# A change to a kernel

A Trainium2 kernel in raw Bass. Each change is traced through the code before it is run; then its result is given, and at the end why.

## The inputs

From the reference program:

~~~python
kernel_name = 'mk_decoder_preln_d1_seqx_r4_f0cea7'
~~~

The reference program's inputs, by name, type and shape:

~~~text
x: float32 [4, 1024, 256]
ctx_768: float32 [4, 77, 192]
L0_attn_W_in: float32 [1088, 256]
L0_attn_dw_weight: float32 [512, 4]
L0_attn_dw_bias: float32 [512]
L0_attn_W_bc: float32 [4096, 512]
L0_attn_W_out: float32 [256, 512]
L0_attn_skip: float32 [512]
L0_attn_A_log: float32 [32, 32]
L0_attn_dt_bias: float32 [32]
L0_xattn_wq: float32 [256, 256]
L0_xattn_bq: float32 [256]
L0_xattn_wk: float32 [192, 256]
L0_xattn_bk: float32 [256]
L0_xattn_wv: float32 [192, 256]
L0_xattn_bv: float32 [256]
L0_xattn_wo: float32 [256, 256]
L0_xattn_bo: float32 [256]
L0_ffn_sW1: float32 [1, 256, 1024]
L0_ffn_sb1: float32 [1, 1024]
L0_ffn_sW2: float32 [1, 1024, 256]
L0_ffn_sb2: float32 [1, 256]
L0_ffn_rW1: float32 [15, 256, 512]
L0_ffn_rb1: float32 [15, 512]
L0_ffn_rW2: float32 [15, 512, 256]
L0_ffn_rb2: float32 [15, 256]
L0_ffn_gW: float32 [256, 15]
L0_ffn_gb: float32 [15]
~~~

## The kernel

This version passes the check below. Parts that the changes do not touch are left out, as marked.

~~~python
from contextlib import ExitStack
import numpy as np
import concourse.bass as bass
# ... lines 4 to 9 stand in the diff
P = 128
B, T, DM = 4, 1024, 256
NTOK = B * T
DI, H, N, DH = 512, 32, 32, 16
KCONV = 4
L = 64
CH = 4
UT = CH * L
NU = NTOK // UT
TT = UT // P
NT = NTOK // P
UPB = T // UT
G, J = 8, 4
# ... lines 23 to 25 left out
class Signal:
    def __init__(self, sem, per):
        self.sem, self.per = sem, per
    def wait(self, eng, u, k):
        eng.wait_ge(self.sem, k if u is None else u * self.per + k)
def constants():
    c = {}
    c["ident"] = np.eye(P, dtype=np.float32)
    jn = np.arange(P) // N
    c["sel4"] = (jn[:, None] == np.arange(J)[None]).astype(np.float32)
    c["blockd"] = (jn[:, None] == (np.arange(J * DH) // DH)[None]).astype(np.float32)
    h = np.arange(64) % H
    c["selh"] = (h[:, None, None] == (np.arange(G)[:, None] * J + jn[None])[None]).astype(np.float32)
    c["causal"] = (np.arange(L)[None] >= (np.arange(P) % L)[:, None]).astype(np.float32)
    r = np.ones((P, 2 * CH * L), np.float32)
    r[:, ::L] = 0
    c["resetm"] = r
    c["contm"] = np.tile((np.arange(NU) % UPB != 0).astype(np.float32)[None], (P, 1))
# ... lines 44 to 49 stand in the diff
PA = PT // P
PBANKS = 5
SV, SW = 16.0, 64.0
PRING = [("xT", 0), ("xT", 1)] + [("val", m) for m in range(4)] + [("par",)]
PRING += [("gate", a) for a in range(PA)] + [("vt", a) for a in range(PA)]
PIDX = {k: i for i, k in enumerate(PRING)}
assert len(PRING) % PBANKS == 0
def projections(nc, d, x, st):
    with ExitStack() as ctx:
        def sb(name, shape, dt=F32):
            return ctx.enter_context(nc.sbuf_tensor("p_" + name, shape, dt))
        def ps(name, shape):
            return ctx.enter_context(nc.psum_tensor("pp_" + name, shape, F32))
        def sem(name):
            return ctx.enter_context(nc.semaphore("p_" + name))
        ident = sb("ident", [P, P])
# ... lines 66 to 71 left out
        mv = sb("mv", [P, NT, 2])
        std = sb("std", [P, NT])
        rstd = sb("rstd", [P, NT])
        xn = sb("xn", [P, 2, PA, DM])
        xnt = sb("xnt", [P, 2, PT])
# ... lines 77 to 86 left out
        w_loaded = sem("w_loaded")
        NW = 4
# ... lines 89 to 93 left out
        xn_ready = Signal(sem("xn_ready"), 1)
# ... lines 95 to 104 left out
        stored = [Signal(sem(f"stored{i}"), 16 * 4) for i in range(2)]
        w_in = sem("w_in")
# ... lines 107 to 120 left out
        block = ctx.enter_context(nc.Block())
        @block.sync
        def _(sp):
            sp.dma_start(xt[:], x.rearrange("(n p) m -> p n m", p=P)).then_inc(x_in, 16)
            for dst, src in ((ident[:], d["ident"]), (win[:], d["W_in"].rearrange("(k p) o -> p k o", p=P)),
                             (convw[:], d["dw_weight"].rearrange("(k p) c -> p k c", p=P)),
                             (convb[:], d["conv_bias"])):
                sp.dma_start(dst, src).then_inc(w_loaded, 16)
            def body(u, par, i):
                raw_ready.wait(sp, u, 1)
                for q in range(2):
                    sp.dma_start(st["raw"][q, bass.ds(i, 1), :, par * PT:(par + 1) * PT].rearrange("a h t -> h (a t)"),
                                 rawp[q * H:(q + 1) * H, :]).then_inc(raw_out.sem, 16)
                sg_ready.wait(sp, u, PA)
                sp.dma_start(st["sg"].rearrange("(u a p) m -> u p a m", a=PA, p=P)[u], sg[:, par]) \
                    .then_inc(stored[par].sem, 16)
                vtok_ready.wait(sp, u, 2 * PA)
                sp.dma_start(st["vtok"].rearrange("(u a p) m -> u p a m", a=PA, p=P)[u], vtok[:, par]) \
                    .then_inc(stored[par].sem, 16)
                vlo_ready.wait(sp, u, 1)
                for v in range(2):
                    sp.dma_start(st["vhl"][2 * u + v], vhl[:, par, :, :, v * UT:(v + 1) * UT]) \
                        .then_inc(stored[par].sem, 16)
            passes(sp, body)
            for s in stored:
                sp.wait_ge(s.sem, 64 * (NPASS // 2) + 64)
            sp.wait_ge(raw_out.sem, 32 * NPASS + 32)
        @block.tensor
        def _(pe):
            pe.wait_ge(w_loaded, 16 * NW)
            def body(u, par, i):
# ... lines 152 to 159 left out
                xn_ready.wait(pe, u, 1)
# ... lines 161 to 192 left out
        def _(act):
# ... lines 194 to 201 left out
            def body(u, par, i):
# ... lines 203 to 227 left out
        def _(pool):
            for i in range(DI // P):
                pool.dma_start(wf[:], wv[i]).then_inc(w_in, 16)
                pool.wait_ge(w_in, 16 * i + 16)
                nc.gpsimd.tensor_scalar(whl[:, 0], wf[:], SW, None, ALU.mult).then_inc(whi_ready, 1)
                pool.wait_ge(whi_ready, 2 * i + 1)
                nc.gpsimd.tensor_scalar(wf[:], wf[:], SW, None, ALU.mult).then_inc(whi_ready, 1)
                pool.wait_ge(whi_ready, 2 * i + 2)
                nc.gpsimd.tensor_tensor(whl[:, 1], wf[:], whl[:, 0], ALU.subtract).then_inc(wlo_ready, 1)
                pool.wait_ge(wlo_ready, i + 1)
                pool.dma_start(wov[i], whl[:]).then_inc(w_out, 16)
                pool.wait_ge(w_out, 16 * i + 16)
        @block.vector
        def _(dve):
# ... lines 242 to 257 left out
            def body(u, par, i):
                dve.sem_clear(step)
                chain = [0]
                def link(ins):
                    chain[0] += 1
                    ins.then_inc(step, 1)
                    dve.wait_ge(step, chain[0])
# ... lines 265 to 289 left out
def parameters(nc, d, st):
    with ExitStack() as ctx:
        def sb(name, shape):
            return ctx.enter_context(nc.sbuf_tensor("q_" + name, shape, F32))
        def sem(name):
            return ctx.enter_context(nc.semaphore("q_" + name))
        NC = T // L
        ident = sb("ident", [P, P])
# ... lines 298 to 300 left out
        ones = sb("ones", [P, T])
# ... lines 302 to 312 left out
        stored = sem("stored")
        step = sem("step")
        block = ctx.enter_context(nc.Block())
        @block.sync
        def _(sp):
            sp.dma_start(ident[:], d["ident"]).then_inc(loaded, 16)
            sp.dma_start(dtb[:], d["dt_bias_b"]).then_inc(loaded, 16)
            for q in range(2):
                sp.dma_start(raw[:, q, :], st["raw"][q].rearrange("b h t -> (b h) t")).then_inc(loaded, 16)
            sp.wait_ge(q_ready, 1)
            for b in range(B):
                r = slice(b * H, (b + 1) * H)
                us = slice(b * UPB, (b + 1) * UPB)
                for q in range(4):
                    sp.dma_start(st["q4"][us, q].rearrange("c h t -> h c t"),
                                 q4[r, q].rearrange("h (c t) -> h c t", c=UPB)).then_inc(stored, 16)
                sp.dma_start(st["qend"][us].rearrange("u h c -> h u c"),
                             qx[r].rearrange("h (u c) -> h u c", u=UPB)).then_inc(stored, 16)
            sp.wait_ge(pts_ready, 6)
            sp.dma_start(st["ptok"].rearrange("(b c) p q a h -> p (b c) (q a h)", b=B),
                         pts[:].rearrange("p b c q a h -> p (b c) (q a h)")).then_inc(stored, 16)
            sp.wait_ge(stored, 16 * (5 * B + 1))
        @block.tensor
        def _(pe):
            pe.wait_ge(loaded, 64)
            pe.wait_ge(q_ready, 1)
            for q in range(3):
                for n in range(8):
                    mm = pe.transpose(tp[:, 2 * q + n // 4, n % 4, :], qd[:, q, n * P:(n + 1) * P], ident[:])
                    if n % 4 == 3:
                        mm.then_inc(t_full, 1)
        @block.scalar
        def _(act):
            act.wait_ge(loaded, 64)
            nc.scalar.activation(raw[:, 0, :], raw[:, 0, :], ACT.Exp, bias=dtb[:, 0:1]).then_inc(act_ready, 1)
            nc.scalar.activation(raw[:, 1, :], raw[:, 1, :], ACT.Tanh, scale=0.5).then_inc(act_ready, 1)
            for q in range(3):
                for half in range(2):
                    act.wait_ge(t_full, 2 * q + half + 1)
                    for a in range(TT):
                        ins = nc.scalar.copy(
                            pts[:, :, 2 * half:2 * half + 2, q, a, :],
                            tp[:, 2 * q + half, a::TT, :].rearrange("p c (b h) -> p b c h", b=B))
                    ins.then_inc(pts_ready, 1)
        @block.vector
        def _(dve):
            V = nc.vector
            chain = [0]
            def link(ins):
                chain[0] += 1
                ins.then_inc(step, 1)
                dve.wait_ge(step, chain[0])
# ... lines 365 to 405 left out
def mixer(nc, d, st, x, x1):
    with ExitStack() as ctx:
        def sb(name, shape, dt=F32):
            return ctx.enter_context(nc.sbuf_tensor(name, shape, dt))
        def ps(name, shape):
            return ctx.enter_context(nc.psum_tensor(name, shape, F32))
        def sem(name):
            return ctx.enter_context(nc.semaphore(name))
        ident = sb("ident", [P, P])
# ... lines 415 to 472 left out
        yp_bank = ps("yp", [P, 512])
        ssp = ssp_bank[:, 0:G * TT * 2 * J].rearrange("p (g a v j) -> p g a v j", g=G, a=TT, v=2)
        yp = yp_bank[:, 0:TT * J * DH].rearrange("p (a e) -> p a e", a=TT)
        kp = ps("kp", [P, 4, 512])
        w_loaded = sem("w_loaded")
        NW = 12
# ... lines 479 to 506 left out
        h_ready = Signal(sem("h_ready"), 4 * CH + 1)
# ... lines 508 to 532 left out
        block = ctx.enter_context(nc.Block())
# ... lines 534 to 593 left out
        def _(pe):
# ... lines 595 to 733 left out
        def _(act):
# ... lines 735 to 738 left out
            def coefs(o, g):
                for q in range(2):
                    src = o[:, q * UT:(q + 1) * UT].rearrange("p (c t) -> p c t", c=CH)
                    dst = coef[:, :, q, g * CH:(g + 1) * CH].rearrange("p t c -> p c t")
# ... lines 743 to 749 left out
            with act.Fori(0, NU) as u:
# ... lines 751 to 767 left out
                for s in range(G + 2):
# ... lines 769 to 774 left out
                    if s >= 2:
# ... lines 776 to 779 left out
                        for odd in range(2):
                            o = take(("G", g, odd))
                            for j in range(J):
                                r = slice(N * j, N * j + N)
                                src = o[r, 0:TT * 2 * J * DH].rearrange("p (a v e) -> p a v e", a=TT, v=2)
# ... lines 785 to 812 left out
        def _(pool):
# ... lines 814 to 864 left out
        def _(dve):
            chain = [0]
            def link(ins):
                chain[0] += 1
                ins.then_inc(step, 1)
                dve.wait_ge(step, chain[0])
# ... lines 871 to 881 left out
            with dve.Fori(0, NU) as u:
# ... lines 883 to 913 left out
                def input_side(g):
# ... lines 915 to 920 left out
                    V.tensor_tensor(bt[:, g, 1, :], m2[:, 0, :], m1[:, 0, :], ALU.subtract).then_inc(bt_ready.sem, 1)
                    bt_ready.wait(dve, u, g + 1)
                for s in range(G + 1):
# ... lines 924 to 933 left out
                    if s % 2 == 1:
# ... lines 935 to 937 left out
                        V.tensor_tensor_scan(pi, resetm[:], pi, 0.0, ALU.mult, ALU.add).then_inc(scan_ready.sem, 1)
# ... lines 939 to 954 left out
                def output_side(g):
# ... lines 956 to 964 left out
                    V.tensor_tensor(ct[:, g % 3], ct[:, g % 3], m2[:], ALU.add).then_inc(ct_ready.sem, 1)
                    ct_ready.wait(dve, u, g + 1)
                def mask(g):
                    k_ready.wait(dve, u, g + 1)
                    if g == 0:
                        h_ready.wait(dve, u, h_ready.per)
# ... lines 971 to 992 left out
                o_ready.wait(dve, u, TT)
                V.tensor_tensor(x1s[:], kp[:, 0:TT, 0:DM], x1s[:], ALU.add).then_inc(x1_ready.sem, 1)
def attention(nc, d, x, x1):
    st = {k: nc.dram_tensor(k + "_scratch", shape, dt).ap() for k, shape, dt in (
        ("raw", (2, B, H, T), F32), ("sg", (NTOK, DI), F32), ("vtok", (NTOK, DI), F32),
        ("vhl", (NU, P, 2, 4, UT), F16), ("whl", (P, 2, 4, H * 4 * N), F16),
        ("q4", (NU, 4, H, UT), F32), ("qend", (NU, H, CH), F32), ("ptok", (NU, P, 3, TT, H), F32))}
    projections(nc, d, x, st)
    parameters(nc, d, st)
    mixer(nc, d, st, x, x1)
# ... lines 1003 to 1009 stand in the diff
    for s in range(XT + 3):
        if 1 <= s <= XT:
            tiles.append(("O", s - 1))
        if 2 <= s <= XT + 1:
            tiles.append(("oT", s - 2))
        if s >= 3:
            tiles.append(("out", s - 3))
    return tiles
XRING = cross_ring()
XIDX = {k: i for i, k in enumerate(XRING)}
assert len(XRING) % 2 == 0
def cross_attention(nc, d, x1, xres):
    with ExitStack() as ctx:
        def sb(name, shape):
            return ctx.enter_context(nc.sbuf_tensor("x_" + name, shape, F32))
        def ps(name, shape):
            return ctx.enter_context(nc.psum_tensor("xp_" + name, shape, F32))
        def sem(name):
            return ctx.enter_context(nc.semaphore("x_" + name))
        ident = sb("ident", [P, P])
        parity = sb("parity", [P, 2])
        ones = sb("ones", [1, P])
# ... lines 1032 to 1048 left out
        mv = sb("mv", [P, XT, 2])
        std = sb("std", [P, XT])
        rstd = sb("rstd", [P, XT])
        xn = sb("xn", [P, XT, DM])
        xnt = sb("xnt", [P, 2, T])
        qt = sb("qt", [P, 2, T])
        mx = sb("mx", [P, 2, 4, 4])
# ... lines 1056 to 1063 left out
        w_loaded = sem("w_loaded")
        NW = 13
        eps_ready = sem("eps_ready")
# ... lines 1067 to 1072 left out
        rstd_ready = Signal(sem("rstd_ready"), 1)
        xn_ready = Signal(sem("xn_ready"), XT)
# ... lines 1075 to 1095 left out
        block = ctx.enter_context(nc.Block())
        @block.sync
        def _(sp):
            for dst, src in (
                    (ident[:], d["ident"]), (parity[:], d["parity"]), (ones[:], d["onesrow"]),
                    (wq[:], d["wq"].rearrange("(k p) o -> p k o", p=P)),
                    (wo[:], d["wo"].rearrange("(k p) o -> p k o", p=P)),
                    (wka[:], d["wk"][0:P]), (wkb[:], d["wk"][P:DC]), (wva[:], d["wv"][0:P]), (wvb[:], d["wv"][P:DC]),
                    (bq[:], d["bq"]), (bk[:], d["bk"]), (bv[:], d["bv"]), (bo[:], d["bo"])):
                sp.dma_start(dst, src).then_inc(w_loaded, 16)
            sp.sem_inc(kv_taken.sem, 1)
            with sp.Fori(0, B) as b:
                kv_taken.wait(sp, b, 1)
                sp.dma_start(xres[:, bass.ds(b * XT, XT), :], x1v[:, bass.ds(b * XT, XT), :]).then_inc(x_in.sem, 16)
                sp.dma_start(ca[:], d["ctxT"][bass.ds(b, 1), 0:P].rearrange("a p s -> p (a s)")).then_inc(c_in.sem, 16)
                sp.dma_start(cb[:], d["ctxT"][bass.ds(b, 1), P:DC].rearrange("a p s -> p (a s)")) \
                    .then_inc(c_in.sem, 16)
        @block.tensor
        def _(pe):
            pe.wait_ge(w_loaded, 16 * NW)
            pe.wait_ge(eps_ready, 2)
            with pe.Fori(0, B) as b:
# ... lines 1118 to 1133 left out
                pe.matmul(o[0:SK, 0:DM], ones[:, 0:SK], bv[:], start=False, stop=True).then_inc(ring_full.sem, 1)
# ... lines 1135 to 1153 left out
                for s in range(XT + 3):
# ... lines 1155 to 1189 left out
                    if s >= 3:
# ... lines 1191 to 1195 left out
                        pe.matmul(o[:, 0:DM], ones[:], bo[:], start=False, stop=True).then_inc(ring_full.sem, 1)
                x2_ready.wait(pe, b, XT)
        @block.scalar
        def _(act):
            act.wait_ge(w_loaded, 16 * NW)
            act.wait_ge(eps_ready, 2)
            with act.Fori(0, B) as b:
# ... lines 1203 to 1207 left out
                for m in range(2):
                    nc.scalar.activation(kraw[:, m, :], o[:, m * SK:(m + 1) * SK], ACT.Identity,
                                         bias=bk[:, m:m + 1]).then_inc(kraw_ready.sem, 1)
# ... lines 1211 to 1214 left out
                nc.scalar.activation(std[:], mv[:, :, 1], ACT.Sqrt, bias=epsln[:, 0:1]).then_inc(std_ready.sem, 1)
# ... lines 1216 to 1224 left out
                for s in range(XT + 2):
                    if 1 <= s <= XT:
                        i = s - 1
                        for q in range(4):
# ... lines 1229 to 1231 left out
                            nc.scalar.activation(pt[:, i % 2, 4 * q:4 * q + 4, :],
                                                 ptp[0:SK, q % 2, :].rearrange("p (h t) -> p h t", h=4),
                                                 ACT.Exp, scale=DQ ** -0.5).then_inc(pt_ready.sem, 1)
# ... lines 1235 to 1240 left out
        def _(dve):
            V = nc.vector
            V.memset(epsln[:], EPS_LN).then_inc(eps_ready, 1)
            V.memset(va[:], 1.0).then_inc(eps_ready, 1)
            dve.wait_ge(w_loaded, 16 * NW)
            with dve.Fori(0, B) as b:
# ... lines 1247 to 1256 left out
                V.reciprocal(rstd[:], std[:]).then_inc(rstd_ready.sem, 1)
                rstd_ready.wait(dve, b, 1)
                for i in range(XT):
                    V.tensor_scalar(xn[:, i, :], xres[:, bass.ds(b * XT + i, 1), :].rearrange("p a m -> p (a m)"),
                                    mv[:, i, 0:1], rstd[:, i:i + 1], ALU.subtract, ALU.mult).then_inc(xn_ready.sem, 1)
# ... lines 1262 to 1265 left out
                for s in range(XT + 3):
                    if s < XT:
                        s_full.wait(dve, b, s + 1)
                        sc = sp_[:, :, 0:4 * SK].rearrange("p r (q k) -> p r q k", q=4)
                        V.tensor_reduce(mx[:, s % 2], sc, AX.X, ALU.max).then_inc(mx_ready.sem, 1)
# ... lines 1271 to 1274 left out
                    if 1 <= s <= XT:
# ... lines 1276 to 1278 left out
                        V.reciprocal(rec[:], o[:, :, DQ]).then_inc(rec_ready.sem, 1)
                        rec_ready.wait(dve, b, i + 1)
                        V.tensor_tensor(osb[:, i % 2].rearrange("p (h e) -> p h e", h=16), o[:, :, 0:DQ],
                                        rec[:].unsqueeze(2).broadcast_to([P, 16, DQ]), ALU.mult) \
                            .then_inc(o_ready.sem, 1)
                    if s >= 3:
                        i = s - 3
                        ring_full.wait(dve, b, XIDX[("out", i)] + 1)
                        xr = xres[:, bass.ds(b * XT + i, 1), :].rearrange("p a m -> p (a m)")
                        V.tensor_tensor(xr, ring[:, XIDX[("out", i)] % 2, 0:DM], xr, ALU.add).then_inc(x2_ready.sem, 1)
        @block.gpsimd
        def _(pool):
# ... lines 1291 to 1345 stand in the diff
        b2_full = sem("b2_full")
        w_in = [sem(f"w_in{i}") for i in range(2)]
        h_full = sem("h_full")
# ... lines 1349 to 1360 stand in the diff
            def load(e, par):
                sp.dma_start(w1[:, par], d["W1"][bass.ds(e, 1)].rearrange("a (k p) f -> p (a k) f", p=P)) \
                    .then_inc(w_in[par], 16)
# ... lines 1364 to 1385 stand in the diff
            for i in range(NT):
                pe.wait_ge(xn_ready, i + 1)
# ... lines 1388 to 1394 stand in the diff
                if i >= 2:
                    pe.wait_ge(lg_ready, i - 1)
                o = yp[:, i % 2, 0:NE]
# ... lines 1398 to 1409 stand in the diff
                        pe.wait_ge(acc_ready, i - 2)
# ... lines 1411 to 1440 stand in the diff
            nc.scalar.activation(std[:], mv[:, :, 1], ACT.Sqrt, bias=epsln[:, 0:1]).then_inc(std_ready, 1)
            act.wait_ge(w_loaded, 16 * NW)
            for i in range(NT):
                act.wait_ge(xt_full, i + 1)
                nc.scalar.copy(xnt[:, :, i * P:(i + 1) * P], hp[:, i % 2, 0:2 * P].rearrange("p (k t) -> p k t", k=2)) \
                    .then_inc(xnt_ready, 1)
# ... lines 1447 to 1475 stand in the diff
            chain = [0]
            def link(ins):
# ... lines 1478 to 1485 stand in the diff
            link(ins)
            for i in range(NT):
                ins = V.bn_aggr(mv[:, i, :], bst[:, i, :])
            ins.then_inc(mv_ready, 1)
# ... lines 1490 to 1534 stand in the diff
    if stage > 1:
        with nc.sbuf_tensor("xres", [P, NT, DM], F32) as xres:
            cross_attention(nc, d, x1, xres)
            experts(nc, d, xres, out)
def layouts(inputs):
    r = {"x": inputs["x"]}
    w = np.asarray(inputs["L0_attn_W_in"])
    order = np.concatenate([np.arange(2 * DI), 2 * DI + 2 * np.arange(H), 2 * DI + 2 * np.arange(H) + 1])
    r["W_in"] = w[order].T
    w = np.asarray(inputs["L0_attn_W_bc"]).reshape(G, J, 4, N, DI)
# ... lines 1545 to 1554 left out
    for k in ("wq", "wk"):
        r[k] = inputs["L0_xattn_" + k]
    r["wv"] = np.asarray(inputs["L0_xattn_wv"])[:, cols]
    r["bv"] = np.asarray(inputs["L0_xattn_bv"])[cols][None]
    r["wo"] = np.asarray(inputs["L0_xattn_wo"])[cols]
    r["bo"] = np.asarray(inputs["L0_xattn_bo"])[None]
    for k in ("bq", "bk"):
        r[k] = np.asarray(inputs["L0_xattn_" + k]).reshape(2, P).T
    ffn = {k[7:]: np.asarray(v) for k, v in inputs.items() if k.startswith("L0_ffn_")}
    r["gW"], r["gb"] = ffn["gW"], ffn["gb"][None]
# ... lines 1565 to 1572 stand in the diff
    import numpy as _np
    import concourse.bacc as _bacc
    from concourse import mybir as _mybir
    from concourse.bass_utils import run_bass_kernel_spmd as _run
    nc = _bacc.Bacc("TRN2", target_bir_lowering=False, num_devices=1)
    arrays, args = {}, {}
    for name, a in layouts(inputs).items():
        arrays[f"in_{name}_dram"] = a
        args[name] = nc.dram_tensor(f"in_{name}_dram", a.shape, _mybir.dt.from_np(a.dtype), kind="ExternalInput").ap()
    out = nc.dram_tensor("out_0_dram", (B, T, DM), F32, kind="ExternalOutput").ap()
# ... lines 1583 to 1585 left out
~~~

## The check

Each version is built for the chip and then run in the instruction-level simulator with its race detector on. The run must end, and the outputs must be finite and agree with the reference within bounds. A version can fail by a data race, a semaphore race, a deadlock, NaN or inf, wrong values, a read of memory that it has not written, or a refusal by the build. The simulator fills memory that was never written with NaN and refuses most reads of bytes that still belong to an earlier tile. The race detector takes semaphore waits and drains, with what follows from them, as order. Queue order serves between TensorE's matmuls and transposes, except in the row-tile case below; on another engine it does not order a compute instruction's write after an earlier compute instruction's read, whatever the distance. It also counts as data races, when nothing orders them, two engines on one PSUM bank and 32-partition quadrant, reads included; two matmuls from different row tiles of one tiling mode into one bank and quadrant; and two Pool instructions in which different Q7 cores both read or both write the same 16 partitions, the cores being counted from each operand's start partition. A wait on an engine's compute instruction covers its earlier compute instructions. Most reads of SBUF or PSUM bytes last written under another tensor's name are refused, padding included.

## Change 1, to the kernel above

~~~diff
--- before.py
+++ after.py
@@ -4,6 +4,7 @@
 from concourse import mybir
 F32 = mybir.dt.float32
 F16 = mybir.dt.float16
+I32 = mybir.dt.int32
 ALU = mybir.AluOpType
 ACT = mybir.ActivationFunctionType
 AX = mybir.AxisListType
@@ -44,6 +45,10 @@
     par = (np.arange(P) // 16) % 2
     c["parity"] = np.stack([par == 0, par == 1], 1).astype(np.float32)
     c["onesrow"] = np.ones((1, P), np.float32)
+    c["allones"] = np.ones((P, P), np.float32)
+    c["before"] = (np.arange(P)[:, None] < np.arange(P)[None]).astype(np.float32)
+    c["thr"] = np.tile(np.arange(NTOK // RT, dtype=np.float32)[None] * RT, (P, 1))
+    c["tids"] = np.arange(NRT + 2, dtype=np.float32)[None]
     return c
 PT = 512
 NPASS = NTOK // PT
@@ -1003,7 +1008,6 @@
 SK, DC = 77, 192
 DQ = DM // 16
 XT = T // P
-NE, NX, FF = 15, 17, 512
 def cross_ring():
     tiles = [("kT",), ("v",)] + [("xT", i) for i in range(XT // 2)]
     tiles += [("qT", m, i) for m in range(2) for i in range(T // 512)]
@@ -1291,55 +1295,90 @@
             with pool.Fori(0, B) as b:
                 ring_full.wait(pool, b, 2)
                 pool.sem_inc(kv_taken.sem, 1)
+NE, TOPK, FF = 15, 3, 512
+RT = 256
+NRT = (TOPK * NTOK + NE * (RT - 1)) // RT
+NROW = (NRT + 2) * RT
+XP = 24
 def experts(nc, d, xres, out):
     with ExitStack() as ctx:
-        def sb(name, shape):
-            return ctx.enter_context(nc.sbuf_tensor("f_" + name, shape, F32))
+        def sb(name, shape, dt=F32):
+            return ctx.enter_context(nc.sbuf_tensor("f_" + name, shape, dt))
         def ps(name, shape):
             return ctx.enter_context(nc.psum_tensor("fp_" + name, shape, F32))
         def sem(name):
             return ctx.enter_context(nc.semaphore("f_" + name))
+        xg = nc.dram_tensor("xg_scratch", (NROW, DM), F32).ap()
+        yg = nc.dram_tensor("yg_scratch", (NROW, DM), F32).ap()
         NB = NTOK // 512
         ident = sb("ident", [P, P])
         ones = sb("ones", [1, P])
+        before = sb("before", [P, P])
+        allones = sb("allones", [P, P])
+        thr = sb("thr", [P, NTOK // RT])
+        tids = sb("tids", [1, NRT + 2])
         gw = sb("gw", [P, 2, NE])
         gb = sb("gb", [1, NE])
         b1 = sb("b1", [P, 2, 4])
-        b2 = sb("b2", [NX, DM])
+        b2 = sb("b2", [NE + 1, DM])
         w1 = sb("w1", [P, 2, 2, FF])
         w2 = sb("w2", [P, 2, 4, DM])
         epsln = sb("epsln", [P, 1])
+        zeros = sb("zeros", [P, NROW * DM // P // 8])
         bst = sb("bst", [P, NT, 6])
         mv = sb("mv", [P, NT, 2])
         std = sb("std", [P, NT])
         rstd = sb("rstd", [P, NT])
-        xn = sb("xn", [P, 2, DM])
+        xn = sb("xn", [P, NT, DM])
         xnt = sb("xnt", [P, 2, NTOK])
         lg = sb("lg", [P, NT, NE])
-        nmx = sb("nmx", [P, NT])
+        mx = sb("mx", [P, NT])
         sm = sb("sm", [P, NT])
-        pr = sb("pr", [P, 2, 24])
-        top = sb("top", [P, 8])
-        rest = sb("rest", [P, 24])
-        gate = sb("gate", [P, NT, NX])
-        gt = sb("gt", [NX, 2, P])
+        pr = sb("pr", [P, NT, XP])
+        top = sb("top", [P, NT, 8])
+        rest = sb("rest", [P, NT, XP])
+        mask = sb("mask", [P, NT, NE])
+        gate = sb("gate", [P, NT, NE + 1])
+        gt = sb("gt", [NE + 1, 2, P])
+        off = sb("off", [P, NT + 1, NE])
+        cmp_ = sb("cmp", [P, NE, NTOK // RT])
+        incl = sb("incl", [P, NE + 1])
+        ntl = sb("ntl", [P, NE])
+        first = sb("first", [P, NE])
+        sv = sb("sv", [P, NT, NE])
+        s8 = sb("s8", [P, NT, 8])
+        rowid = sb("rowid", [P, NT, TOPK], I32)
+        eq = sb("eq", [P, NT, NE])
+        gk = sb("gk", [P, TOPK, NT])
+        tcmp = sb("tcmp", [1, NRT + 2, NE])
+        tef = sb("tef", [1, NRT + 2])
+        te = sb("te", [1, NRT + 2], I32)
         hT = sb("hT", [P, 2, 4, 512])
+        xr = sb("xr", [P, 2, 2, DM])
+        xrt = sb("xrt", [P, 2, 2, RT])
+        yr = sb("yr", [P, 2, 2, DM])
         hp = ps("h", [P, 4, 512])
         yp = ps("y", [P, 4, 512])
         w_loaded = sem("w_loaded")
+        NW = 9
         mv_ready = sem("mv_ready")
         std_ready = sem("std_ready")
-        rstd_ready = sem("rstd_ready")
-        eps_ready = sem("eps_ready")
+        zeros_ready = sem("zeros_ready")
+        zeroed = sem("zeroed")
         xn_ready = sem("xn_ready")
         xt_full = sem("xt_full")
         xnt_ready = sem("xnt_ready")
         lg_full = sem("lg_full")
         lg_ready = sem("lg_ready")
+        cent_ready = sem("cent_ready")
         prob_ready = sem("prob_ready")
         step = sem("step")
-        nmx_ready = sem("nmx_ready")
         gate_ready = sem("gate_ready")
+        cum_full = sem("cum_full")
+        cum_used = sem("cum_used")
+        te_ready = sem("te_ready")
+        rowid_ready = sem("rowid_ready")
+        scattered = sem("scattered")
         gt_full = sem("gt_full")
         gt_ready = sem("gt_ready")
         acc_ready = sem("acc_ready")
@@ -1349,12 +1388,26 @@
         h_ready = sem("h_ready")
         y_full = sem("y_full")
         y_used = sem("y_used")
+        xr_in = sem("xr_in")
+        xrt_full = sem("xrt_full")
+        xrt_ready = sem("xrt_ready")
+        hr_full = sem("hr_full")
+        hr_ready = sem("hr_ready")
+        yr_full = sem("yr_full")
+        yr_ready = sem("yr_ready")
+        yr_out = [sem(f"yr_out{i}") for i in range(2)]
+        gathered = sem("gathered")
+        combined = sem("combined")
         stored = sem("stored")
-        NW = 5
+        outv = out.rearrange("(n p) m -> p n m", p=P)
+        xgv = xg.rearrange("(t a p) m -> t p a m", a=2, p=P)
+        ygv = yg.rearrange("(t a p) m -> t p a m", a=2, p=P)
+        zv = xg.rearrange("(q p a) m -> q p (a m)", q=8, p=P)
         block = ctx.enter_context(nc.Block())
         @block.sync
         def _(sp):
-            for dst, src in ((ident[:], d["ident"]), (ones[:], d["onesrow"]),
+            for dst, src in ((ident[:], d["ident"]), (ones[:], d["onesrow"]), (before[:], d["before"]),
+                             (allones[:], d["allones"]), (thr[:], d["thr"]), (tids[:], d["tids"]),
                              (gw[:], d["gW"].rearrange("(k p) e -> p k e", p=P)), (gb[:], d["gb"]),
                              (b2[:], d["b2"])):
                 sp.dma_start(dst, src).then_inc(w_loaded, 16)
@@ -1364,22 +1417,49 @@
                 sp.dma_start(w2[:, par], d["W2"][bass.ds(e, 1)].rearrange("a (k p) f -> p (a k) f", p=P)) \
                     .then_inc(w_in[par], 16)
                 sp.dma_start(b1[:, par], d["b1"][bass.ds(e, 1)].rearrange("a p f -> p (a f)")).then_inc(w_in[par], 16)
-            load(0, 0)
-            load(1, 1)
-            with sp.Fori(0, 7) as i:
+            load(NE, 0)
+            load(NE + 1, 1)
+            sp.wait_ge(zeros_ready, 1)
+            for q in range(8):
+                sp.dma_start(zv[q], zeros[:]).then_inc(zeroed, 16)
+            def load_routed(t, par):
+                load(sp.value_load(te[0:1, bass.ds(t, 1)], min_val=0, max_val=NE - 1), par)
+                sp.dma_start(xr[:, par], xgv[t]).then_inc(xr_in, 16)
+            sp.wait_ge(te_ready, 1)
+            sp.wait_ge(scattered, 16 * NT * TOPK)
+            for par in range(2):
+                sp.wait_ge(y_full, (par + 1) * 2 * NB + 4)
+                load_routed(par, par)
+            with sp.Fori(0, NRT // 2) as i:
                 for par in range(2):
-                    sp.wait_ge(y_full, (2 * i + par + 1) * (2 * NB) + 4)
-                    load(2 * i + par + 2, par)
-            sp.wait_ge(y_full, 15 * 2 * NB + 4)
-            load(16, 0)
-            sp.wait_ge(y_used, NX * 2 * NB + 4)
-            sp.dma_start(out.rearrange("(n p) m -> p n m", p=P), xres[:]).then_inc(stored, 16)
-            sp.wait_ge(stored, 16)
-        def all_experts(eng, body):
-            with eng.Fori(0, 8) as i:
-                for par in range(2):
-                    body(2 * i + par, par, i)
-            body(16, 0, 8)
+                    t = 2 * i + par
+                    sp.wait_ge(yr_full, t + 3)
+                    load_routed(t + 2, par)
+                    sp.wait_ge(yr_ready, t + 3)
+                    sp.dma_start(ygv[t], yr[:, par]).then_inc(yr_out[par], 16)
+            for c in range(8):
+                sp.wait_ge(combined, NT * (TOPK - 1) + 4 * c + 4)
+                sp.dma_start(outv[:, 4 * c:4 * c + 4, :], xres[:, 4 * c:4 * c + 4, :]).then_inc(stored, 16)
+            sp.wait_ge(stored, 16 * 8)
+        @block.gpsimd
+        def _(pool):
+            pool.wait_ge(zeroed, 16 * 8)
+            pool.wait_ge(xn_ready, NT)
+            pool.wait_ge(rowid_ready, 1)
+            for n in range(NT):
+                for k in range(TOPK):
+                    pool.indirect_dma_start(xg, bass.IndirectOffsetOnAxis(ap=rowid[:, n, k:k + 1], axis=0),
+                                            xn[:, n, :], None).then_inc(scattered, 16)
+            pool.wait_ge(scattered, 16 * NT * TOPK)
+            for par in range(2):
+                pool.wait_ge(yr_out[par], 16 * (NRT // 2) + 16)
+            for k in range(TOPK):
+                for n in range(NT):
+                    if k > 0:
+                        pool.wait_ge(combined, (k - 1) * NT + n + 1)
+                    pool.indirect_dma_start(xn[:, n, :], None, yg,
+                                            bass.IndirectOffsetOnAxis(ap=rowid[:, n, k:k + 1], axis=0)) \
+                        .then_inc(gathered, 16)
         @block.tensor
         def _(pe):
             pe.wait_ge(w_loaded, 16 * NW)
@@ -1388,7 +1468,7 @@
                 if i >= 2:
                     pe.wait_ge(xnt_ready, i - 1)
                 for k in range(2):
-                    mm = pe.transpose(hp[:, i % 2, k * P:(k + 1) * P], xn[:, i % 2, k * P:(k + 1) * P], ident[:])
+                    mm = pe.transpose(hp[:, i % 2, k * P:(k + 1) * P], xn[:, i, k * P:(k + 1) * P], ident[:])
                 mm.then_inc(xt_full, 1)
             for i in range(NT):
                 pe.wait_ge(xnt_ready, i + 1)
@@ -1398,12 +1478,16 @@
                 for k in range(2):
                     pe.matmul(o, xnt[:, k, i * P:(i + 1) * P], gw[:, k, :], start=(k == 0), stop=False)
                 pe.matmul(o, ones[:], gb[:], start=False, stop=True).then_inc(lg_full, 1)
+            pe.wait_ge(gate_ready, 1)
+            pe.wait_ge(lg_ready, NT)
+            flat = mask[:].rearrange("p n e -> p (n e)")
+            pe.matmul(yp[:, 0, 0:NT * NE], before[:], flat, start=True, stop=True)
+            pe.matmul(yp[:, 1, 0:NT * NE], allones[:], flat, start=True, stop=True).then_inc(cum_full, 1)
             for i in range(NT + 1):
                 if i < NT:
-                    pe.wait_ge(gate_ready, i + 1)
                     if i >= 2:
                         pe.wait_ge(gt_ready, i - 1)
-                    pe.transpose(hp[0:NX, i % 2, 0:P], gate[:, i, :], ident[:]).then_inc(gt_full, 1)
+                    pe.transpose(hp[0:NE + 1, i % 2, 0:P], gate[:, i, :], ident[:]).then_inc(gt_full, 1)
                 if i >= 1:
                     pe.wait_ge(gt_ready, i)
                     if i >= 3:
@@ -1411,30 +1495,61 @@
                     pe.matmul(yp[:, 2 + (i - 1) % 2, 0:DM], gt[:, (i - 1) % 2, :], b2[:], start=True, stop=True) \
                         .then_inc(b2_full, 1)
             pe.wait_ge(acc_ready, NT)
+            pe.wait_ge(cum_used, 1)
             pe.sem_inc(y_full, 4)
-            def expert(e, par, k_e):
-                pe.wait_ge(w_in[par], 48 * k_e + 48)
-                for nb in range(NB + 1):
-                    if nb < NB:
+            for e in range(2):
+                pe.wait_ge(w_in[e], 48)
+                with pe.Fori(0, NB // 2) as ib:
+                    for q in range(2):
+                        nb = 2 * ib + q
                         for f in range(4):
-                            pe.wait_ge(h_ready, (e * NB + nb) * 4 + f + 1)
+                            pe.wait_ge(h_ready, nb * 4 + (e * NB * 4 + f + 1))
                             for k in range(2):
-                                mm = pe.matmul(hp[:, f, :], w1[:, par, k, f * P:(f + 1) * P],
-                                               xnt[:, k, nb * 512:(nb + 1) * 512], start=(k == 0), stop=(k == 1))
+                                mm = pe.matmul(hp[:, f, :], w1[:, e, k, f * P:(f + 1) * P],
+                                               xnt[:, k, bass.ds(nb * 512, 512)], start=(k == 0), stop=(k == 1))
                             mm.then_inc(h_full, 1)
-                    if nb >= 1:
-                        q = nb - 1
-                        pe.wait_ge(h_ready, (e * NB + q) * 4 + 8)
+                        pe.wait_ge(h_ready, nb * 4 + (e * NB * 4 + 8))
                         for a in range(4):
                             if a % 2 == 0:
-                                pe.wait_ge(y_used, (e * NB + q) * 2 + a // 2 + 1)
+                                pe.wait_ge(y_used, nb * 2 + (e * NB * 2 + a // 2 + 1))
                             for f in range(4):
-                                mm = pe.matmul(yp[:, 2 * (q % 2) + a // 2, (a % 2) * DM:(a % 2 + 1) * DM],
-                                               hT[:, q % 2, f, a * P:(a + 1) * P], w2[:, par, f, :],
+                                mm = pe.matmul(yp[:, 2 * q + a // 2, (a % 2) * DM:(a % 2 + 1) * DM],
+                                               hT[:, q, f, a * P:(a + 1) * P], w2[:, e, f, :],
                                                start=(f == 0), stop=(f == 3))
                             if a % 2 == 1:
                                 mm.then_inc(y_full, 1)
-            all_experts(pe, expert)
+            pe.wait_ge(h_ready, 2 * NB * 4 + 4)
+            pe.wait_ge(y_used, 2 * NB * 2 + 4)
+            pe.sem_inc(yr_full, 2)
+            def turn(par):
+                for k in range(2):
+                    for a in range(2):
+                        mm = pe.transpose(yp[:, 2 + par, k * RT + a * P:k * RT + (a + 1) * P],
+                                          xr[:, par, a, k * P:(k + 1) * P], ident[:])
+                mm.then_inc(xrt_full, 1)
+            pe.wait_ge(xr_in, 16)
+            turn(0)
+            with pe.Fori(0, NRT // 2) as i:
+                for par in range(2):
+                    t = 2 * i + par
+                    pe.wait_ge(xrt_ready, t + 1)
+                    pe.wait_ge(w_in[par], i * 48 + 96)
+                    for f in range(4):
+                        pe.wait_ge(hr_ready, t * 4 + f + 1)
+                        for k in range(2):
+                            mm = pe.matmul(hp[:, 2 * par + f // 2, (f % 2) * RT:(f % 2 + 1) * RT],
+                                           w1[:, par, k, f * P:(f + 1) * P], xrt[:, par, k, :],
+                                           start=(k == 0), stop=(k == 1))
+                        mm.then_inc(hr_full, 1)
+                    pe.wait_ge(xr_in, t * 16 + 32)
+                    turn(1 - par)
+                    pe.wait_ge(yr_ready, t + 1)
+                    pe.wait_ge(hr_ready, t * 4 + 12)
+                    for a in range(2):
+                        for f in range(4):
+                            mm = pe.matmul(yp[:, par, a * DM:(a + 1) * DM], hT[:, par, f, a * P:(a + 1) * P],
+                                           w2[:, par, f, :], start=(f == 0), stop=(f == 3))
+                    mm.then_inc(yr_full, 1)
         @block.scalar
         def _(act):
             act.wait_ge(mv_ready, 1)
@@ -1447,29 +1562,40 @@
             for i in range(NT):
                 act.wait_ge(lg_full, i + 1)
                 nc.scalar.copy(lg[:, i, :], yp[:, i % 2, 0:NE]).then_inc(lg_ready, 1)
-            act.wait_ge(nmx_ready, 1)
-            def gates_out(i):
+            act.wait_ge(cent_ready, 1)
+            nc.scalar.activation(lg[:], lg[:], ACT.Exp).then_inc(prob_ready, 1)
+            for i in range(NT):
                 act.wait_ge(gt_full, i + 1)
                 if i >= 2:
                     act.wait_ge(b2_full, i - 1)
-                nc.scalar.copy(gt[:, i % 2, :], hp[0:NX, i % 2, 0:P]).then_inc(gt_ready, 1)
-            for i in range(NT):
-                if i >= 2:
-                    act.wait_ge(gate_ready, i - 1)
-                nc.scalar.activation(pr[:, i % 2, 0:NE], lg[:, i, :], ACT.Exp, bias=nmx[:, i:i + 1],
-                                     accum_out=sm[:, i:i + 1]).then_inc(prob_ready, 1)
-                if i >= 1:
-                    gates_out(i - 1)
-            gates_out(NT - 1)
+                nc.scalar.copy(gt[:, i % 2, :], hp[0:NE + 1, i % 2, 0:P]).then_inc(gt_ready, 1)
             act.sem_inc(h_ready, 4)
-            def expert(e, par, k_e):
-                for nb in range(NB):
-                    act.wait_ge(y_full, (e * NB + nb) * 2 + 2)
+            act.sem_inc(hr_ready, 8)
+            for e in range(2):
+                with act.Fori(0, NB // 2) as ib:
+                    for q in range(2):
+                        nb = 2 * ib + q
+                        act.wait_ge(y_full, nb * 2 + (e * NB * 2 + 2))
+                        for f in range(4):
+                            act.wait_ge(h_full, nb * 4 + (e * NB * 4 + f + 1))
+                            nc.scalar.activation(hT[:, q, f, :], hp[:, f, :], ACT.Gelu,
+                                                 bias=b1[:, e, f:f + 1]).then_inc(h_ready, 1)
+            act.wait_ge(y_full, 2 * NB * 2 + 4)
+            def turned(par):
+                nc.scalar.copy(xrt[:, par], yp[:, 2 + par, :].rearrange("p (k t) -> p k t", k=2)) \
+                    .then_inc(xrt_ready, 1)
+            act.wait_ge(xrt_full, 1)
+            turned(0)
+            with act.Fori(0, NRT // 2) as i:
+                for par in range(2):
+                    t = 2 * i + par
+                    act.wait_ge(yr_full, t + 1)
                     for f in range(4):
-                        act.wait_ge(h_full, (e * NB + nb) * 4 + f + 1)
-                        nc.scalar.activation(hT[:, nb % 2, f, :], hp[:, f, :], ACT.Gelu,
-                                             bias=b1[:, par, f:f + 1]).then_inc(h_ready, 1)
-            all_experts(act, expert)
+                        act.wait_ge(hr_full, t * 4 + f + 1)
+                        nc.scalar.activation(hT[:, par, f, 0:RT], hp[:, 2 * par + f // 2, (f % 2) * RT:(f % 2 + 1) * RT],
+                                             ACT.Gelu, bias=b1[:, par, f:f + 1]).then_inc(hr_ready, 1)
+                    act.wait_ge(xrt_full, t + 2)
+                    turned(1 - par)
         @block.vector
         def _(dve):
             V = nc.vector
@@ -1478,8 +1604,11 @@
                 chain[0] += 1
                 ins.then_inc(step, 1)
                 dve.wait_ge(step, chain[0])
+            V.memset(zeros[:], 0.0).then_inc(zeros_ready, 1)
             V.memset(pr[:], -1.0)
             V.memset(gate[:], 1.0)
+            V.memset(off[:], 0.0)
+            V.memset(incl[:], 0.0)
             link(V.memset(epsln[:], EPS_LN))
             for i in range(NT):
                 ins = V.bn_stats(bst[:, i, :], xres[:, i, :])
@@ -1490,45 +1619,91 @@
             dve.wait_ge(std_ready, 1)
             link(V.reciprocal(rstd[:], std[:]))
             for i in range(NT):
-                if i >= 2:
-                    dve.wait_ge(xt_full, i - 1)
-                V.tensor_scalar(xn[:, i % 2, :], xres[:, i, :], mv[:, i, 0:1], rstd[:, i:i + 1],
+                V.tensor_scalar(xn[:, i, :], xres[:, i, :], mv[:, i, 0:1], rstd[:, i:i + 1],
                                 ALU.subtract, ALU.mult).then_inc(xn_ready, 1)
-                dve.wait_ge(xn_ready, i + 1)
-                ins = V.tensor_tensor(xres[:, i, :], xres[:, i, :], xn[:, i % 2, :], ALU.add)
+            dve.wait_ge(xn_ready, NT)
+            for i in range(0, NT, 4):
+                ins = V.tensor_tensor(xres[:, i:i + 4, :], xres[:, i:i + 4, :], xn[:, i:i + 4, :], ALU.add)
             link(ins)
+            dve.wait_ge(w_loaded, 16 * NW)
             dve.wait_ge(lg_ready, NT)
-            link(V.tensor_reduce(nmx[:], lg[:], AX.X, ALU.max))
-            V.tensor_scalar(nmx[:], nmx[:], -1.0, None, ALU.mult).then_inc(nmx_ready, 1)
-            for i in range(NT + 1):
-                if i < NT:
-                    dve.wait_ge(prob_ready, i + 1)
-                    link(V.reciprocal(sm[:, i:i + 1], sm[:, i:i + 1]))
-                    link(V.tensor_scalar(pr[:, i % 2, 0:NE], pr[:, i % 2, 0:NE], sm[:, i:i + 1], None, ALU.mult))
-                    link(V.max(top[:], pr[:, i % 2, :]))
-                    link(V.memset(top[:, 3:8], -1.0))
-                    link(V.match_replace(rest[:], top[:], pr[:, i % 2, :], 0.0))
-                    V.tensor_tensor(gate[:, i, 0:NE], pr[:, i % 2, 0:NE], rest[:, 0:NE], ALU.subtract) \
-                        .then_inc(gate_ready, 1)
-                if i >= 1:
-                    dve.wait_ge(b2_full, i)
-                    V.tensor_tensor(xres[:, i - 1, :], yp[:, 2 + (i - 1) % 2, 0:DM], xres[:, i - 1, :], ALU.add) \
-                        .then_inc(acc_ready, 1)
-            dve.wait_ge(gate_ready, NT)
+            def per(v, k):
+                return v.unsqueeze(2).broadcast_to([P, v.shape[1], k])
+            def each(v, k):
+                return v.unsqueeze(1).broadcast_to([v.shape[0], k, v.shape[1]])
+            link(V.tensor_reduce(mx[:], lg[:], AX.X, ALU.max))
+            V.tensor_tensor(lg[:], lg[:], per(mx[:], NE), ALU.subtract).then_inc(cent_ready, 1)
+            dve.wait_ge(prob_ready, 1)
+            link(V.tensor_reduce(sm[:], lg[:], AX.X, ALU.add))
+            link(V.reciprocal(sm[:], sm[:]))
+            link(V.tensor_tensor(pr[:, :, 0:NE], lg[:], per(sm[:], NE), ALU.mult))
+            for i in range(NT):
+                ins = V.max(top[:, i, :], pr[:, i, :])
+            link(ins)
+            link(V.memset(top[:, :, TOPK:8], -1.0))
+            for i in range(NT):
+                ins = V.match_replace(rest[:, i, :], top[:, i, :], pr[:, i, :], -1.0)
+            link(ins)
+            link(V.tensor_scalar(mask[:], rest[:, :, 0:NE], 0.0, None, ALU.is_lt))
+            V.tensor_tensor(gate[:, :, 0:NE], pr[:, :, 0:NE], mask[:], ALU.mult).then_inc(gate_ready, 1)
+            dve.wait_ge(cum_full, 1)
+            cum = yp[:, 0, 0:NT * NE].rearrange("p (n e) -> p n e", n=NT)
+            tot = yp[:, 1, 0:NT * NE].rearrange("p (n e) -> p n e", n=NT)
+            for n in range(NT):
+                link(V.tensor_tensor(off[:, n + 1, :], tot[:, n, :], off[:, n, :], ALU.add))
+            link(V.tensor_tensor(cmp_[:], per(off[:, NT, :], NTOK // RT), each(thr[:], NE), ALU.is_gt))
+            link(V.tensor_reduce(ntl[:], cmp_[:], AX.X, ALU.add))
+            for e in range(NE):
+                link(V.tensor_tensor(incl[:, e + 1:e + 2], incl[:, e:e + 1], ntl[:, e:e + 1], ALU.add))
+            link(V.tensor_tensor(tcmp[:], tids[:].unsqueeze(2).broadcast_to([1, NRT + 2, NE]),
+                                 each(incl[0:1, 1:], NRT + 2), ALU.is_ge))
+            link(V.tensor_reduce(tef[:], tcmp[:], AX.X, ALU.add))
+            V.tensor_scalar(te[:], tef[:], NE - 1.0, None, ALU.min).then_inc(te_ready, 1)
+            link(V.tensor_scalar(first[:], incl[:, 0:NE], float(RT), 1.0, ALU.mult, ALU.add))
+            V.tensor_tensor(sv[:], cum, off[:, 0:NT, :], ALU.add).then_inc(cum_used, 1)
+            dve.wait_ge(cum_used, 1)
+            link(V.tensor_tensor(sv[:], sv[:], each(first[:], NT), ALU.add))
+            link(V.tensor_tensor(sv[:], sv[:], mask[:], ALU.mult))
+            for n in range(NT):
+                ins = V.max(s8[:, n, :], sv[:, n, :])
+            link(ins)
+            V.tensor_scalar(rowid[:], s8[:, :, 0:TOPK], 1.0, None, ALU.subtract).then_inc(rowid_ready, 1)
+            for k in range(TOPK):
+                link(V.tensor_tensor(eq[:], sv[:], per(s8[:, :, k], NE), ALU.is_equal))
+                link(V.tensor_tensor(eq[:], eq[:], gate[:, :, 0:NE], ALU.mult))
+                link(V.tensor_reduce(gk[:, k, :], eq[:], AX.X, ALU.add))
+            for i in range(NT):
+                dve.wait_ge(b2_full, i + 1)
+                V.tensor_tensor(xres[:, i, :], yp[:, 2 + i % 2, 0:DM], xres[:, i, :], ALU.add).then_inc(acc_ready, 1)
+            dve.wait_ge(acc_ready, NT)
             dve.sem_inc(y_used, 4)
-            def expert(e, par, k_e):
-                for nb in range(NB):
-                    for half in range(2):
-                        n2 = (e * NB + nb) * 2 + half
-                        dve.wait_ge(y_full, n2 + 5)
-                        dve.wait_ge(y_used, n2 + 1)
-                        for a in range(2):
-                            i = nb * 4 + half * 2 + a
-                            ins = V.scalar_tensor_tensor(
-                                xres[:, i, :], yp[:, 2 * (nb % 2) + half, a * DM:(a + 1) * DM],
-                                gate[:, i, bass.ds(e, 1)], xres[:, i, :], ALU.mult, ALU.add)
-                        ins.then_inc(y_used, 1)
-            all_experts(dve, expert)
+            for e in range(2):
+                with dve.Fori(0, NB // 2) as ib:
+                    for q in range(2):
+                        nb = 2 * ib + q
+                        for half in range(2):
+                            dve.wait_ge(y_full, nb * 2 + (e * NB * 2 + half + 5))
+                            dve.wait_ge(y_used, nb * 2 + (e * NB * 2 + half + 1))
+                            xr2 = xres[:, bass.ds(nb * 4 + half * 2, 2), :]
+                            V.tensor_tensor(xr2, yp[:, 2 * q + half, :].rearrange("p (a m) -> p a m", a=2),
+                                            xr2, ALU.add).then_inc(y_used, 1)
+            for s in yr_out:
+                dve.sem_inc(s, 16)
+            dve.sem_inc(yr_ready, 2)
+            with dve.Fori(0, NRT // 2) as i:
+                for par in range(2):
+                    t = 2 * i + par
+                    dve.wait_ge(yr_full, t + 3)
+                    dve.wait_ge(yr_out[par], i * 16 + 16)
+                    V.tensor_copy(yr[:, par], yp[:, par, :].rearrange("p (a m) -> p a m", a=2)).then_inc(yr_ready, 1)
+            dve.wait_ge(y_used, 2 * NB * 2 + 4)
+            for k in range(TOPK):
+                for n in range(NT):
+                    dve.wait_ge(gathered, 16 * (k * NT + n + 1))
+                    if k > 0:
+                        dve.wait_ge(combined, (k - 1) * NT + n + 1)
+                    V.scalar_tensor_tensor(xres[:, n, :], xn[:, n, :], gk[:, k, n:n + 1], xres[:, n, :],
+                                           ALU.mult, ALU.add).then_inc(combined, 1)
 def program(nc, d, out, stage=3):
     x1 = nc.dram_tensor("x1_scratch", (NTOK, DM), F32).ap() if stage > 1 else out
     attention(nc, d, d["x"].rearrange("b t m -> (b t) m"), x1)
@@ -1565,8 +1740,8 @@
     sw1 = ffn["sW1"][0].reshape(DM, 2, FF).transpose(1, 0, 2)
     r["W1"] = np.concatenate([ffn["rW1"], sw1])
     r["W2"] = np.concatenate([ffn["rW2"], ffn["sW2"][0].reshape(2, FF, DM)])
-    r["b1"] = np.concatenate([ffn["rb1"], ffn["sb1"][0].reshape(2, FF)]).reshape(NX, 4, P).transpose(0, 2, 1)
-    r["b2"] = np.concatenate([ffn["rb2"], ffn["sb2"], np.zeros((1, DM), np.float32)])
+    r["b1"] = np.concatenate([ffn["rb1"], ffn["sb1"][0].reshape(2, FF)]).reshape(NE + 2, 4, P).transpose(0, 2, 1)
+    r["b2"] = np.concatenate([ffn["rb2"], ffn["sb2"]])
     r.update(constants())
     return {k: np.ascontiguousarray(v) for k, v in r.items()}
 def kernel(**inputs):
~~~

### Trace

1. Hunks in order.
 - Header and constants: `I32`; `allones`, `before`, `thr` [128,16], `tids` [1,64].
 - Sizes: `NE=15`, `TOPK=3`, `RT=256`, `NRT=(12288+3825)//256=62`, `NROW=16384`.
 - Tiles: `zeros`, all-token `xn`, routing tables, `xr`, `xrt`, `yr`, and DRAM `xg`, `yg`.
 - Semaphores: many new ones. `w_in` and `yr_out` are per parity; `xr_in`, `gathered` and `scattered` are single.
 - Sync: shared experts loaded first, `xg` zeroed, then `load_routed`, stores to `yg`, output in 8 pieces.
 - Pool: scatter of `xn` rows, then gathers back into `xn`.
 - TensorE: count matmuls into `yp` banks 0 and 1, shared experts in `Fori`, routed loop using `hp[:, 2*par + f//2, ...]`.
 - ScalarE: whole-tensor Exp, Gelu loops, `turned`.
 - VectorE: batched top-3, slot numbers, routed copies, combine.
 - Layouts: `b1` has 17 rows, `b2` has 16.

2. Space. The large tiles are `xres` 32, `xn` 32, `xnt` 32, `w1` 8, `w2` 8, `hT` 16, `zeros` 16, and `xr`+`xrt`+`yr` 12 KiB, or 156 KiB. The small ones come to about 32 KiB. The sum near 188 KiB is well under 208 KiB. `hp` and `yp` fill all eight PSUM banks exactly.

3. Routing arithmetic. `cmp_` counts j with total > 256j, j=0..15, which is ceil(total/256), at most 16. `incl` is the inclusive tile count, at most 62 in all. `te` counts `incl[e+1] <= t` and is clamped to 14, so the spare tiles 62 and 63 load expert 14 harmlessly. Slots are `cum + off + 256*incl + 1`, masked, and the three largest minus one are the row ids. They are distinct, as a scatter requires. The pad of -1 in `pr` matches the -1 in `top[3:8]` and becomes -1 again, so `rest < 0` inside the first 15 columns marks just the top three. The values look right.

4. First reads on VectorE. `pr`, `gate`, `off` and `incl` are memset before `link(V.memset(epsln...))`, and that wait covers earlier instructions of the engine. The scan over `off` and `incl` links each step. `thr` and `tids` are covered by `dve.wait_ge(w_loaded, 16 * NW)`, and NW=9 matches the nine listed loads.

5. Does the count matmul collide with the logits in `yp`? `pe.wait_ge(lg_ready, NT)` precedes it. Its 480 columns fit a bank. VectorE reads banks 0 and 1 while TensorE writes b2 results in banks 2 and 3, and `pe.wait_ge(cum_used, 1)` precedes the shared experts' use of banks 0 and 1. Closed.

6. Shared experts. `y_full` gets 4, then 16 per expert. For e=0, nb=0, ScalarE needs `y_full >= 2`. VectorE needs 5 for half 0 and 6 for half 1. Each bank's `y_full` comes only after both its halves (`if a % 2 == 1`), and TensorE rewrites the bank only after its wait on `y_used`, so no reader shares a bank with the writer. `hp[:, f, :]` takes one whole bank per f, and TensorE rewrites bank f only after `h_ready` reaches nb*4+f+1, which is the previous block's Gelu. Closed.

7. Weight reload. Sync waits for `y_full >= 20` and then 36 before the first routed loads, when experts 0 and 1 are finished. In the loop `yr_full >= t+3` means tile t is finished. TensorE waits for `i*48+96` on the parity's own semaphore, with three DMAs of 16 per load. These are exact counts.

8. Can the first wait on `xr_in` be met by the wrong load? Sync issues tile 0's load after `y_full >= 20` and tile 1's after 36, with no wait for tile 0's landing. TensorE does `pe.wait_ge(xr_in, 16)` and reads `xr[:, 0]`. Two DMAs in flight share one semaphore, and the Trainium skill's DMA page says such an intermediate count can be filled by the later DMA's engines. Later trips are exact: the wait for 16(t+2) comes before tile t's last matmul, which gates the load of tile t+2. So the first wait alone is ambiguous. `gathered` has the same form: for k=0 the Pool queue issues 32 gathers unwaited, while VectorE waits for 16, 32 and so on. Whether the checker credits queue order between DMAs of one queue is not visible. This is a possible fault.

9. Routed h banks. Tile t uses `hp[:, 2 * par + f // 2, (f % 2) * RT:(f % 2 + 1) * RT]`. For t=0, f=0 takes bank 0 columns 0–255 and f=1 takes bank 0 columns 256–511. After f=0 `mm.then_inc(hr_full, 1)` sets 1, and ScalarE passes `hr_full >= t*4+f+1 = 1` and `yr_full >= 1` (set to 2 in advance). It then reads bank 0.

10. What holds TensorE's f=1 off bank 0 meanwhile? Only `pe.wait_ge(hr_ready, t * 4 + f + 1)`, which is 2, and `act.sem_inc(hr_ready, 8)` has already supplied 8. So TensorE writes bank 0, all four quadrants, while ScalarE reads it. Middle trip, t=30: f=1 needs 122, and 8+4*28+2=122 is tile 28's f=1 Gelu, again not tile 30's f=0. Last trip, t=61: f=1 needs 246, tile 59's f=1. The same holds for f=2 and f=3 in bank `2*par+1`. Disjoint columns do not help: the skill's PSUM page makes bank × quadrant the unit and says such a pair collides. No line closes this.

11. Remaining routed hazards. `yp` bank par is rewritten after `yr_ready >= t+1`, the copy of tile t-2. Bank 2+(1-par) is rewritten after `xrt_ready >= t+1`. `xrt[1-par]` is overwritten after all four `hr_full` of tile t, hence after tile t-1's reads. `yr[par]` waits for `yr_out[par] >= 16i+16`. The `yr_out` pre-increment precedes the first store, because that store needs `yr_ready >= 3`. Counts end together: `yr_full` 64, `yr_ready` 64, `yr_out` 512 each. No deadlock appears. Gathers with k > 0 rewrite `xn[:, n]` after `combined`.

12. Weighing. The build and routing values look sound. Two places stay open. The `xr_in` and `gathered` counts are ambiguous unless DMAs on one queue are credited with order; if they are not, a semaphore race would be named slightly earlier. The `hp` bank shared by f=0 and f=1 has TensorE writing against a ScalarE read with no ordering wait in any of 62 tiles, which the check counts as a data race outright. The forecast is a PSUM bank conflict reported as a data race, with a semaphore race as the alternative.

Verdict before the run: it fails with a data race (chance of passing: 7 in 100).

### Result

The version failed with a semaphore race.

~~~text
SemaphoreRace: SP (I-5329) increments semaphore 226:f_xr_in from 16 to 32 and is not ordered after PE (I-6806)'s wait for it >= 16, which can be met by SP (I-5307) (incremented it to 16) and also by this update: on hardware the wait may pass after either.
~~~

## Trying a fix

Step 8 found it: SP I-5307 and I-5329 are likely tile 0's and tile 1's loads on f_xr_in, and PE I-6806 is the wait for 16. Its `gathered` count has the same slip. Steps 9 and 10 give the separate `hp` bank conflict, mended too.

~~~diff
--- before.py
+++ after.py
@@ -1389,5 +1389,5 @@
         y_full = sem("y_full")
         y_used = sem("y_used")
-        xr_in = sem("xr_in")
+        xr_in = [sem(f"xr_in{i}") for i in range(2)]
         xrt_full = sem("xrt_full")
         xrt_ready = sem("xrt_ready")
@@ -1397,5 +1397,5 @@
         yr_ready = sem("yr_ready")
         yr_out = [sem(f"yr_out{i}") for i in range(2)]
-        gathered = sem("gathered")
+        gathered = [sem(f"gathered{i}") for i in range(4)]
         combined = sem("combined")
         stored = sem("stored")
@@ -1425,5 +1425,5 @@
             def load_routed(t, par):
                 load(sp.value_load(te[0:1, bass.ds(t, 1)], min_val=0, max_val=NE - 1), par)
-                sp.dma_start(xr[:, par], xgv[t]).then_inc(xr_in, 16)
+                sp.dma_start(xr[:, par], xgv[t]).then_inc(xr_in[par], 16)
             sp.wait_ge(te_ready, 1)
             sp.wait_ge(scattered, 16 * NT * TOPK)
@@ -1456,9 +1456,10 @@
             for k in range(TOPK):
                 for n in range(NT):
-                    if k > 0:
-                        pool.wait_ge(combined, (k - 1) * NT + n + 1)
+                    m = k * NT + n
+                    if m >= 4:
+                        pool.wait_ge(combined, m - 3)
                     pool.indirect_dma_start(xn[:, n, :], None, yg,
                                             bass.IndirectOffsetOnAxis(ap=rowid[:, n, k:k + 1], axis=0)) \
-                        .then_inc(gathered, 16)
+                        .then_inc(gathered[m % 4], 16)
         @block.tensor
         def _(pe):
@@ -1528,5 +1529,5 @@
                                           xr[:, par, a, k * P:(k + 1) * P], ident[:])
                 mm.then_inc(xrt_full, 1)
-            pe.wait_ge(xr_in, 16)
+            pe.wait_ge(xr_in[0], 16)
             turn(0)
             with pe.Fori(0, NRT // 2) as i:
@@ -1538,12 +1539,12 @@
                         pe.wait_ge(hr_ready, t * 4 + f + 1)
                         for k in range(2):
-                            mm = pe.matmul(hp[:, 2 * par + f // 2, (f % 2) * RT:(f % 2 + 1) * RT],
+                            mm = pe.matmul(hp[:, f, 0:RT],
                                            w1[:, par, k, f * P:(f + 1) * P], xrt[:, par, k, :],
                                            start=(k == 0), stop=(k == 1))
                         mm.then_inc(hr_full, 1)
-                    pe.wait_ge(xr_in, t * 16 + 32)
+                    pe.wait_ge(xr_in[1 - par], i * 16 + (16 * par + 16))
                     turn(1 - par)
                     pe.wait_ge(yr_ready, t + 1)
-                    pe.wait_ge(hr_ready, t * 4 + 12)
+                    pe.wait_ge(hr_ready, t * 4 + 8)
                     for a in range(2):
                         for f in range(4):
@@ -1571,5 +1572,5 @@
                 nc.scalar.copy(gt[:, i % 2, :], hp[0:NE + 1, i % 2, 0:P]).then_inc(gt_ready, 1)
             act.sem_inc(h_ready, 4)
-            act.sem_inc(hr_ready, 8)
+            act.sem_inc(hr_ready, 4)
             for e in range(2):
                 with act.Fori(0, NB // 2) as ib:
@@ -1593,5 +1594,5 @@
                     for f in range(4):
                         act.wait_ge(hr_full, t * 4 + f + 1)
-                        nc.scalar.activation(hT[:, par, f, 0:RT], hp[:, 2 * par + f // 2, (f % 2) * RT:(f % 2 + 1) * RT],
+                        nc.scalar.activation(hT[:, par, f, 0:RT], hp[:, f, 0:RT],
                                              ACT.Gelu, bias=b1[:, par, f:f + 1]).then_inc(hr_ready, 1)
                     act.wait_ge(xrt_full, t + 2)
@@ -1700,5 +1701,6 @@
             for k in range(TOPK):
                 for n in range(NT):
-                    dve.wait_ge(gathered, 16 * (k * NT + n + 1))
+                    m = k * NT + n
+                    dve.wait_ge(gathered[m % 4], 16 * (m // 4 + 1))
                     if k > 0:
                         dve.wait_ge(combined, (k - 1) * NT + n + 1)
~~~

Load t+2 raises its parity's count only after `yr_full` reaches t+3, hence after the wait for load t. Gather m follows `combined >= m - 3`, hence the wait for gather m-4. Each f owns an `hp` bank, freed by tile t-1's Gelu through the credit of 4. No SBUF is added. The risks are four more semaphores, near number 256 if they are numbered upwards, and hidden faults in the indirect DMAs or values. Chance of passing: 66 in 100.

The patched version passed the check.

The pass shows that the 12 replaced passages satisfy the check together. No run tested the `gathered` or `hp` hunks alone, and the patched version was not run on a chip. The patch cures the fault. It gives up the 32 unwaited gathers of k=0, since at most four now run ahead of `combined`. The `hp` change adds no order between tiles: the second layer already waited for all four Gelus of its tile, and the next tile's first layer follows it on the TensorE queue.

## Why change 1 failed

The Trainium skill's DMA page decides it: DMAs on one queue complete unordered, and 15 engines of one load plus one of the next make 16. Before the change no `xr` load existed, and the weight loads had a `w_in` per parity.

A chip would be exposed too. If the wait on `scattered` ends only after `y_full` has reached 36, sync issues the two loads with no wait between them that still holds.

The trace in hindsight. Step 8 found the exact wait and pair, and its steady-state claim holds. Its error was to leave open "Whether the checker credits queue order between DMAs of one queue". The check's text takes semaphore waits and drains as order, and the DMA page denies completion order on a queue, so for the two loads' increments of one semaphore the question was closed in print.

Step 12 then ranked the `hp` conflict first, although `pe.wait_ge(xr_in, 16)` and `turn(0)` stand before the `Fori` that holds every routed `hp` access.

The `hp` finding of steps 9 and 10 stands on its arithmetic, but no run reported it. The patched version lacks it: `hp[:, f, 0:RT]` gives each f its own bank, and `act.sem_inc(hr_ready, 4)` makes each first-layer wait mean the previous tile's Gelu.

The `gathered` suspicion is likewise sound, and no run reported it. The patched version has four semaphores, taken by `m % 4`, and each holds one uncounted gather at a time.

To carry over. When a double-buffered DMA load counts on a single semaphore, check the prologue as well as the loop: if nothing orders the second slot's load after the consumer's wait for the first, or after the first load's own full count, that wait is ambiguous. Where several faults stand open, the one that the run meets first is the likelier to be reported.
